# A change to a kernel

A Trainium2 kernel in Tile for eight cores. Each change is traced through the code before it is run; then its result is given, and at the end why.

## The inputs

From the reference program:

~~~python
kernel_name = 'mk_prb_d1_jaxref_r4_e6328b'
~~~

The reference program's inputs, by name, type and shape, before any split over the cores:

~~~text
L0_attn_x: bfloat16 [2, 2048, 256]
L0_attn_W_in: bfloat16 [256, 1024]
L0_attn_conv_w: bfloat16 [4, 1, 512]
L0_attn_conv_b: bfloat16 [512]
L0_attn_W_x: bfloat16 [512, 96]
L0_attn_W_dt: bfloat16 [64, 512]
L0_attn_b_dt: bfloat16 [512]
L0_attn_A_log: bfloat16 [512, 16]
L0_attn_D: bfloat16 [512]
L0_attn_W_out: bfloat16 [512, 256]
L0_ffn_gate_w: bfloat16 [15, 256]
L0_ffn_fc1_w: bfloat16 [15, 512, 256]
L0_ffn_fc1_b: bfloat16 [15, 512]
L0_ffn_geglu_mult: bfloat16 [15, 256]
L0_ffn_fc2_w: bfloat16 [15, 256, 256]
L0_ffn_fc2_b: bfloat16 [15, 256]
L0_ffn_s_fc1_w: bfloat16 [1024, 256]
L0_ffn_s_fc1_b: bfloat16 [1024]
L0_ffn_s_geglu_mult: bfloat16 [512]
L0_ffn_s_fc2_w: bfloat16 [256, 512]
L0_ffn_s_fc2_b: bfloat16 [256]
~~~

## The kernel

This version passes the check below.

~~~python
from contextlib import ExitStack
import numpy as np
import concourse.bass as bass
from concourse import mybir
BF = mybir.dt.bfloat16
F32 = mybir.dt.float32
ACT = mybir.ActivationFunctionType
ALU = mybir.AluOpType
ENG = mybir.EngineType
GROUPS = [list(range(8))]
ALL8 = ("core_a", "core_b", "hbm")
E = 15
NS = 16
def input_shard_spec():
    return {
        "L0_attn_A_log": (("core_b", "hbm"), None),
        "L0_ffn_fc1_w": (None, ("core_b", "hbm"), None),
        "L0_ffn_fc2_w": (None, ("core_b", "hbm"), None),
        "L0_ffn_s_fc1_w": (ALL8, None),
        "L0_ffn_s_fc2_w": (ALL8, None),
    }
def kernel(tc, ins, outs):
    nc = tc.nc
    with ExitStack() as ctx:
        ctx.enter_context(tc.manual_schedule(engines={ENG.PE, ENG.Activation, ENG.DVE, ENG.Pool, ENG.SP}))
        body(tc, nc, ins, outs, ctx)
def body(tc, nc, ins, outs, ctx):
    x = ins["L0_attn_x"]
    out = outs[0]
    const = ctx.enter_context(tc.sbuf_pool(name="const", bufs=1))
    dram = ctx.enter_context(tc.tile_pool(name="dram", bufs=1, space=bass.MemoryType.DRAM))
    accp = ctx.enter_context(tc.psum_pool(name="accp", bufs=1))
    psp = ctx.enter_context(tc.psum_pool(name="psp", bufs=4))
    yps = ctx.enter_context(tc.psum_pool(name="yps", bufs=2))
    ffp = ctx.enter_context(tc.sbuf_pool(name="ffp", bufs=3))
    cbp = ctx.enter_context(tc.sbuf_pool(name="cbp", bufs=4))
    ectx = ExitStack()
    early_pool = ectx.enter_context(tc.sbuf_pool(name="early_pool", bufs=1, side="right"))
    fctx = ExitStack()
    front = fctx.enter_context(tc.sbuf_pool(name="front", bufs=1))
    def ps(shape, dt, name):
        return psp.tile(shape, dt, name=name, tag="ps")
    def ps2(shape, dt, name):
        return yps.tile(shape, dt, name=name, tag="py")
    win = front.tile([128, 2, 512], BF, name="win")
    win2 = const.tile([128, 2, 512], BF, name="win2")
    s1r = front.tile([128, 256], BF, name="s1r")
    s2r = front.tile([32, 512], BF, name="s2r")
    gw = front.tile([15, 256], BF, name="gw")
    wx = front.tile([128, 4, 96], BF, name="wx")
    nc.sync.dma_start(out=s1r[:], in_=ins["L0_ffn_s_fc1_w"][:, :])
    nc.scalar.dma_start(out=gw[:], in_=ins["L0_ffn_gate_w"][:, :])
    ident = const.tile([128, 128], BF, name="ident")
    nc.gpsimd.memset(ident[:], 0.0)
    nc.gpsimd.affine_select(out=ident[:], in_=ident[:], compare_op=ALU.not_equal, fill=1.0,
                            base=0, pattern=[[-1, 128]], channel_multiplier=1)
    v1 = front.tile([56, 128], BF, name="v1")
    nc.gpsimd.dma_start(out=v1[0:16, :], in_=ins["L0_attn_conv_w"].rearrange("k o (m p) -> (k o m) p", p=128))
    nc.gpsimd.dma_start(out=v1[16:20, :], in_=ins["L0_attn_conv_b"].rearrange("(m p) -> m p", p=128))
    pid = nc.partition_id()
    q = pid % 4
    b = pid // 4
    xt = const.tile([128, 4, 256], BF, name="xt")
    xv = x.rearrange("b (c q p) d -> q b c p d", c=4, q=4)
    nc.sync.dma_start(out=xt[:], in_=xv[bass.ds(q, 1), bass.ds(b, 1)].rearrange("q b c p d -> p (q b c) d"))
    xh = front.tile([12, 256], BF, name="xh")
    xrows = x.rearrange("b t d -> (b t) d")
    r0 = b * 2048 + q * 128
    for c in range(4):
        rr = bass.ds((r0 + 4093) % 4096, 3) if c == 0 else bass.ds(r0 + (c * 512 - 3), 3)
        (nc.scalar if c < 2 else nc.gpsimd).dma_start(out=xh[3 * c:3 * c + 3, :], in_=xrows[rr, :])
    tab = np.ones((8, 12, 1), np.float32)
    tab[0, 0:3] = 0.0
    tab[4, 0:3] = 0.0
    masks = nc.inline_tensor(tab, name="halo_masks")
    hm = front.tile([12, 1], F32, name="hm")
    nc.scalar.dma_start(out=hm[:], in_=masks[bass.ds(pid, 1)].rearrange("a p o -> (a p) o"))
    nc.gpsimd.dma_start(out=v1[40:56, :], in_=ins["L0_ffn_geglu_mult"][bass.ds(b * 7, 8)].rearrange("e (m p) -> (e m) p", p=128))
    nc.gpsimd.dma_start(out=v1[20:24, :], in_=ins["L0_attn_b_dt"].rearrange("(m p) -> m p", p=128))
    nc.gpsimd.dma_start(out=v1[24:28, :], in_=ins["L0_attn_D"].rearrange("(m p) -> m p", p=128))
    nc.gpsimd.dma_start(out=v1[28:36, :], in_=ins["L0_ffn_s_fc1_b"].rearrange("(m p) -> m p", p=128))
    nc.gpsimd.dma_start(out=v1[36:40, :], in_=ins["L0_ffn_s_geglu_mult"].rearrange("(m p) -> m p", p=128))
    fc1r = front.tile([128, 8, 256], BF, name="fc1r")
    fc2r = front.tile([128, 4, 256], BF, name="fc2r")
    f1 = ins["L0_ffn_fc1_w"]
    f2 = ins["L0_ffn_fc2_w"]
    def load_half(hf):
        nc.sync.dma_start(out=fc1r[:, 4 * hf:4 * hf + 4, :], in_=f1[bass.ds(b * 7 + 4 * hf, 4)].rearrange("e r d -> r e d"))
        nc.sync.dma_start(out=fc2r[:, 2 * hf:2 * hf + 2, :],
                          in_=f2[bass.ds(b * 7 + 4 * hf, 4)].rearrange("e d f -> (e d) f").rearrange("(i p) f -> p i f", p=128))
    winv = ins["L0_attn_W_in"].rearrange("(k p) n -> p k n", p=128)
    nc.sync.dma_start(out=win[:], in_=winv[:, :, 0:512])
    nc.sync.dma_start(out=s2r[:], in_=ins["L0_ffn_s_fc2_w"][:, :])
    load_half(0)
    nc.sync.dma_start(out=wx[:], in_=ins["L0_attn_W_x"].rearrange("(m p) n -> p m n", p=128))
    wdt = front.tile([64, 512], BF, name="wdt")
    nc.sync.dma_start(out=wdt[:], in_=ins["L0_attn_W_dt"][:, :])
    alog = front.tile([128, NS], BF, name="alog")
    nc.sync.dma_start(out=alog[:], in_=ins["L0_attn_A_log"][:, :])
    v2 = front.tile([60, 128], BF, name="v2")
    nc.sync.dma_start(out=v2[:], in_=ins["L0_ffn_fc1_b"].rearrange("e (m p) -> (e m) p", p=128))
    wout = const.tile([128, 4, 256], BF, name="wout")
    nc.sync.dma_start(out=wout[:], in_=ins["L0_attn_W_out"].rearrange("(m p) n -> p m n", p=128))
    load_half(1)
    nc.sync.dma_start(out=win2[:], in_=winv[:, :, 512:1024])
    b2 = const.tile([16, 256], BF, name="b2")
    nc.sync.dma_start(out=b2[0:15, :], in_=ins["L0_ffn_fc2_b"][:, :])
    nc.sync.dma_start(out=b2[15:16, :], in_=ins["L0_ffn_s_fc2_b"].rearrange("(o n) -> o n", o=1))
    ex0 = front.tile([128, 1, 2, 4, 2, 128], BF, name="ex0")
    ex1 = early_pool.tile([128, 3, 2, 4, 2, 128], BF, name="ex1")
    nc.vector.memset(ex0[:], 0.0)
    nc.vector.memset(ex1[:], 0.0)
    st = front.tile([128, 5, 6], F32, name="st")
    mv = front.tile([128, 5, 2], F32, name="mv")
    rstd = front.tile([128, 4], F32, name="rstd")
    rsth = front.tile([12, 1], F32, name="rsth")
    xn = front.tile([128, 4, 256], BF, name="xn")
    xnh = front.tile([12, 256], BF, name="xnh")
    comb = const.tile([128, 4, 16], BF, name="comb")
    nc.vector.memset(comb[:, :, 15:16], 1.0)
    for c in range(4):
        nc.vector.bn_stats(out=st[:, c, :], in_=xt[:, c, :])
    for c in range(4):
        nc.vector.bn_aggr(out=mv[:, c, :], in_=st[:, c, :])
    nc.vector.tensor_scalar(out=rstd[:], in0=mv[:, 0:4, 1], scalar1=1e-5, scalar2=None, op0=ALU.add)
    nc.scalar.activation(out=rstd[:], in_=rstd[:], func=ACT.Sqrt)
    nc.vector.bn_stats(out=st[0:12, 4, :], in_=xh[:])
    nc.vector.reciprocal(out=rstd[:], in_=rstd[:])
    for c in range(4):
        nc.vector.tensor_scalar(out=xn[:, c, :], in0=xt[:, c, :], scalar1=mv[:, c, 0:1], scalar2=rstd[:, c:c + 1],
                                op0=ALU.subtract, op1=ALU.mult)
        if c == 0:
            nc.vector.bn_aggr(out=mv[0:12, 4, :], in_=st[0:12, 4, :])
        elif c == 1:
            nc.vector.tensor_scalar(out=rsth[:], in0=mv[0:12, 4, 1:2], scalar1=1e-5, scalar2=None, op0=ALU.add)
            nc.scalar.activation(out=rsth[:], in_=rsth[:], func=ACT.Sqrt)
    nc.vector.reciprocal(out=rsth[:], in_=rsth[:])
    nc.vector.tensor_tensor(out=rsth[:], in0=rsth[:], in1=hm[:], op=ALU.mult)
    nc.vector.tensor_scalar(out=xnh[:], in0=xh[:], scalar1=mv[0:12, 4, 0:1], scalar2=rsth[:],
                            op0=ALU.subtract, op1=ALU.mult)
    stage = [const.tile([128, 768], BF, name="stage%d" % i) for i in range(4)]
    wag = [const.tile([128, 8, 768], BF, name="wag%d" % i) for i in range(4)]
    stage_s = const.tile([128, 384], BF, name="stage_s")
    wag_s = const.tile([128, 8, 384], BF, name="wag_s")
    vt = const.tile([128, 56], F32, name="vt")
    mult = vt[:, 40:56].rearrange("p (e k) -> p k e", k=2)
    pss = ps([128, 384], BF, "pss")
    for k in range(2):
        nc.tensor.transpose(pss[:, k * 128:(k + 1) * 128], s1r[:, k * 128:(k + 1) * 128], ident[:])
    pg = ps2([128, 2, 16], BF, "pg")
    for k in range(2):
        nc.tensor.transpose(pg[:, k, 0:15], gw[:, k * 128:(k + 1) * 128], ident[0:15, 0:15])
    gT = front.tile([128, 2, 15], BF, name="gT")
    nc.scalar.copy(out=gT[:], in_=pg[:, :, 0:15])
    def piece_transposes(i):
        pp = ps2([128, 768], BF, "pp")
        for k in range(2):
            for e in range(2):
                o = (k * 2 + e) * 128
                nc.tensor.transpose(pp[:, o:o + 128], fc1r[:, 2 * i + e, k * 128:(k + 1) * 128], ident[:])
        for k in range(2):
            nc.tensor.transpose(pp[:, 512 + k * 128:640 + k * 128], fc2r[:, i, k * 128:(k + 1) * 128], ident[:])
        return pp
    def piece_store(i, pp):
        nc.vector.tensor_copy(out=stage[i][:, 0:512], in_=pp[:, 0:512])
        nc.vector.tensor_tensor(out=stage[i][:, 512:768].rearrange("p (k e f) -> p k e f", k=2, e=2),
                                in0=pp[:, 512:768].rearrange("p (k e f) -> p k e f", k=2, e=2),
                                in1=mult[:, :, 2 * i:2 * i + 2].unsqueeze(3).to_broadcast([128, 2, 2, 64]), op=ALU.mult)
    xnT = const.tile([128, 2, 4, 131], BF, name="xnT")
    pt = ps([128, 2, 4, 128], BF, "pt")
    for c in range(4):
        for k in range(2):
            nc.tensor.transpose(pt[:, k, c, :], xn[:, c, k * 128:(k + 1) * 128], ident[:])
    ph = ps2([128, 2, 4, 3], BF, "ph")
    for k in range(2):
        nc.tensor.transpose(ph[:, k, :, :].rearrange("p c t -> p (c t)"), xnh[:, k * 128:(k + 1) * 128], ident[0:12, 0:12])
    pv1 = ps2([128, 56], BF, "pv1")
    nc.tensor.transpose(pv1[:], v1[:], ident[0:56, 0:56])
    nc.scalar.copy(out=xnT[:, 1, :, 3:131], in_=pt[:, 1])
    nc.vector.tensor_copy(out=xnT[:, 0, :, 3:131], in_=pt[:, 0])
    nc.vector.tensor_copy(out=xnT[:, :, :, 0:3], in_=ph[:])
    nc.vector.tensor_copy(out=vt[:], in_=pv1[:])
    bcd = dram.tile([32, 4, 8, 128], BF, name="bcd")
    cbd = dram.tile([16, 512], BF, name="cbd")
    rx1 = dram.tile([128, 3, 8, 2, 128], BF, name="rx1")
    yrd = [dram.tile([128, 8, 128], BF, name="yrd%d" % c) for c in range(3)]
    rx0 = const.tile([128, 8, 2, 128], BF, name="rx0")
    yr3 = const.tile([128, 8, 128], BF, name="yr3")
    og = rx0[:].rearrange("p r a i -> p r (a i)")
    blocks = ExitStack()
    state = {}
    def open_block(n, shared):
        blocks.close()
        state["cc"] = blocks.enter_context(tc.collective(replica_groups=GROUPS, sems=n, shared_outs=shared))
        state["ids"] = iter(range(n))
    open_block(11, [bcd[:], rx0[:], rx1[:], wag_s[:]] + [t[:] for t in wag] + [t[:] for t in yrd])
    def send(dst, src, **pattern):
        cc = state["cc"]
        sem = cc.sems[next(state["ids"])]
        inc = cc.remote_dma_broadcast_einops(dst, src, remote_sem=sem, **pattern)
        cc.wait_inc(sem, inc, acquire=[dst])
    def send_weights(i):
        send(wag[i][:], stage[i][:], repeat="R p f -> S p R f")
    diag = front.tile([128, 16, 128], BF, name="diag")
    xs = front.tile([128, 4, 4, 131], BF, name="xs")
    u = const.tile([128, 4, 512], BF, name="u")
    sres = const.tile([128, 4, 512], BF, name="sres")
    for m in range(4):
        for k in range(4):
            i = k * 4 + m
            (nc.vector if m == 0 else nc.gpsimd).tensor_scalar(out=diag[:, i, :], in0=ident[:], scalar1=vt[:, i:i + 1],
                                                              scalar2=None, op0=ALU.mult)
    lg = const.tile([128, 4, 15], F32, name="lg")
    t8 = const.tile([128, 4, 8], F32, name="t8")
    nm = const.tile([128, 4], F32, name="nm")
    el = const.tile([128, 4, 15], F32, name="el")
    se = const.tile([128, 4], F32, name="se")
    den = const.tile([128, 4], F32, name="den")
    combf = const.tile([128, 4, 15], F32, name="combf")
    negA = const.tile([128, NS], F32, name="negA")
    def in_proj(m):
        for hh in range(2):
            pi = ps([128, 2, 131], F32, "pi")
            for k in range(2):
                nc.tensor.matmul(pi[:], win[:, k, m * 128:(m + 1) * 128], xnT[:, k, 2 * hh:2 * hh + 2, :],
                                 start=(k == 0), stop=(k == 1))
            if hh == 0 and m < 3:
                nc.scalar.copy(out=xs[:, m, 0:2, :], in_=pi[:])
            else:
                nc.vector.tensor_copy(out=xs[:, m, 2 * hh:2 * hh + 2, :], in_=pi[:])
    def conv(m):
        pc = ps([128, 4, 128], F32, "pc")
        for k in range(4):
            nc.tensor.matmul(pc[:], diag[:, k * 4 + m, :], xs[:, m, :, k:k + 128], start=(k == 0), stop=(k == 3))
        nc.scalar.activation(out=u[:, m, :], in_=pc[:].rearrange("p c t -> p (c t)"), func=ACT.Silu, bias=vt[:, 16 + m:17 + m])
    in_proj(0)
    for k in range(4):
        nc.tensor.transpose(pss[:, 256 + k * 32:288 + k * 32], s2r[:, k * 128:(k + 1) * 128], ident[0:32, 0:32])
    in_proj(1)
    nc.scalar.copy(out=stage_s[:, 0:256], in_=pss[:, 0:256])
    nc.vector.tensor_tensor(out=stage_s[:, 256:384].rearrange("p (k f) -> p k f", k=4),
                            in0=pss[:, 256:384].rearrange("p (k f) -> p k f", k=4),
                            in1=vt[:, 36:40].unsqueeze(2).to_broadcast([128, 4, 32]), op=ALU.mult)
    send(wag_s[:], stage_s[:], repeat="R p f -> S p R f")
    in_proj(2)
    conv(0)
    in_proj(3)
    conv(1)
    px = ps2([96, 512], F32, "px")
    for m in range(2, 4):
        conv(m)
        nc.tensor.matmul(px[:], wx[:, m - 2, :], u[:, m - 2, :], start=(m == 2), stop=False)
    for m in range(2, 4):
        nc.tensor.matmul(px[:], wx[:, m, :], u[:, m, :], start=False, stop=(m == 3))
    xdbl = front.tile([96, 512], BF, name="xdbl")
    nc.vector.tensor_copy(out=xdbl[0:64], in_=px[0:64])
    nc.vector.tensor_copy(out=xdbl[64:96], in_=px[64:96])
    send(bcd[:], xdbl[64:96, :].rearrange("n (c i) -> n c i", c=4), repeat="R n c i -> S n c R i")
    pds = []
    for m in range(4):
        pd = ps([128, 512], F32, "pd")
        nc.tensor.matmul(pd[:], wdt[:, m * 128:(m + 1) * 128], xdbl[0:64, :], start=True, stop=True)
        pds.append(pd)
    for lo, hi in ((0, 1), (1, 4)):
        for m in range(4):
            nc.scalar.activation(out=(ex1 if lo else ex0)[:, :, bass.ds(b, 1), m, 0, :].rearrange("p c o i -> p (c o) i"), in_=pds[m][:, lo * 128:hi * 128].rearrange("p (c i) -> p c i", i=128),
                                 func=ACT.Softplus, bias=vt[:, 20 + m:21 + m])
    plg = ps2([128, 4, 16], F32, "plg")
    for c in range(4):
        for k in range(2):
            nc.tensor.matmul(plg[:, c, 0:15], xnT[:, k, c, 3:131], gT[:, k, :], start=(k == 0), stop=(k == 1))
    nc.vector.tensor_copy(out=lg[:], in_=plg[:, :, 0:15])
    for c in range(4):
        nc.vector.max(out=t8[:, c, :], in_=lg[:, c, :])
    nc.vector.tensor_scalar(out=nm[:], in0=t8[:, :, 0], scalar1=-1.0, scalar2=None, op0=ALU.mult)
    uv = u[:].rearrange("p m (c i) -> p c m i", c=4)
    def finish_ex(c):
        e = (ex0[:, 0] if c == 0 else ex1[:, c - 1])[:, bass.ds(b, 1)].rearrange("p o m a i -> p (o m) a i")
        nc.vector.tensor_tensor(out=e[:, :, 1, :], in0=e[:, :, 0, :], in1=uv[:, c], op=ALU.mult)
    finish_ex(0)
    send(rx0[:], ex0[:, 0].rearrange("p b m a i -> p (b m) a i"), rearrange="R p S a i -> S p R a i")
    for i in range(4):
        piece_store(i, piece_transposes(i))
        if i:
            finish_ex(i)
    pv2 = ps2([128, 60], BF, "pv2")
    nc.tensor.transpose(pv2[:], v2[:], ident[0:60, 0:60])
    fb = const.tile([128, 60], F32, name="fb")
    nc.vector.tensor_copy(out=fb[:], in_=pv2[:])
    wod = const.tile([128, 4, 256], BF, name="wod")
    for m in range(4):
        nc.gpsimd.tensor_scalar(out=wod[:, m, :], in0=wout[:, m, :], scalar1=vt[:, 24 + m:25 + m], scalar2=None, op0=ALU.mult)
    nc.scalar.activation(out=negA[:], in_=alog[:], func=ACT.Exp)
    nc.vector.tensor_scalar(out=negA[:], in0=negA[:], scalar1=-1.0, scalar2=None, op0=ALU.mult)
    for c in range(4):
        nc.scalar.activation(out=el[:, c, :], in_=lg[:, c, :], func=ACT.Exp, bias=nm[:, c:c + 1], accum_out=se[:, c:c + 1])
    acc = accp.tile([128, 4, 256], F32, name="acc")
    def routing():
        for c in range(4):
            nc.vector.scalar_tensor_tensor(out=combf[:, c, :], in0=lg[:, c, :], scalar=t8[:, c, 2:3], in1=el[:, c, :],
                                           op0=ALU.is_ge, op1=ALU.mult, accum_out=den[:, c:c + 1])
        nc.vector.scalar_tensor_tensor(out=den[:], in0=se[:], scalar=1e-20, in1=den[:], op0=ALU.mult, op1=ALU.add)
        nc.vector.reciprocal(out=den[:], in_=den[:])
        nc.vector.tensor_tensor(out=comb[:, :, 0:15], in0=combf[:], in1=den[:].unsqueeze(2).to_broadcast([128, 4, 15]), op=ALU.mult)
        pcb = ps2([16, 4, 128], BF, "pcb")
        for c in range(4):
            nc.tensor.transpose(pcb[:, c, :], comb[:, c, :], ident[:])
        cbT = const.tile([16, 512], BF, name="cbT")
        nc.vector.tensor_copy(out=cbT[:], in_=pcb[:].rearrange("e c t -> e (c t)"))
        nc.gpsimd.dma_start(out=cbd[:], in_=cbT[:])
        for c in range(4):
            nc.tensor.matmul(acc[:, c, :], cbT[:, c * 128:(c + 1) * 128], b2[:], start=(c % 2 == 0), stop=False, skip_group_check=True)
    def wslot(e):
        hf, i = (0, e) if e < 7 else (1, e - 7)
        return wag[i // 2], 0, hf, i % 2
    def w1(e, mm, k):
        t, off, hf, i = wslot(e)
        o = off + (k * 2 + i) * 128
        return t[:, hf * 4 + mm, o:o + 128]
    def w2(e, k):
        t, off, hf, i = wslot(e)
        o = off + 512 + (k * 2 + i) * 64
        return t[:, hf * 4:hf * 4 + 4, o:o + 64]
    class Unit:
        def __init__(self, lw1, lw2, bias, e):
            self.lw1, self.lw2, self.bias, self.e = lw1, lw2, bias, e
        def load(self):
            if self.e is not None:
                self.cb = cbp.tile([128, 512], BF, name="cb")
                nc.sync.dma_start(out=self.cb[:], in_=cbd[self.e:self.e + 1, :].to_broadcast([128, 512]))
        def fc1(self):
            self.gl = (ffp.tile([128, 2, 512], BF, name="gl", bufs=2) if self.i % 7 < 2
                       else ffp2.tile([128, 2, 512], BF, name="gl", bufs=5))
            self.xh = (ffp if self.i % 4 < 2 else ffp2).tile([128, 2, 512], BF, name="fxh", bufs=2)
            for part, dst, func in ((2, self.gl, ACT.Gelu), (0, self.xh, ACT.Identity)):
                for j in range(2):
                    p = ps([128, 4, 128], F32, "pf")
                    for k in range(2):
                        nc.tensor.matmul(p[:], self.lw1(part + j, k), xnT[:, k, :, 3:131], start=(k == 0), stop=(k == 1))
                    nc.scalar.activation(out=dst[:, j, :], in_=p[:].rearrange("p c t -> p (c t)"), func=func, bias=self.bias(part + j))
        def mul(self):
            nc.vector.tensor_tensor(out=self.gl[:], in0=self.gl[:], in1=self.xh[:], op=ALU.mult)
        def weigh(self):
            if self.e is not None:
                eng = nc.vector if self.last else nc.gpsimd
                eng.tensor_tensor(out=self.gl[:], in0=self.gl[:], in1=self.cb[:].unsqueeze(1).to_broadcast([128, 2, 512]), op=ALU.mult)
        def fc2(self):
            nr = 8 if self.e is None else 4
            for c in range(4):
                for j in range(2):
                    nc.tensor.matmul(acc[:, c, :].rearrange("p (r d) -> p r d", r=nr), self.gl[:, j, c * 128:(c + 1) * 128],
                                     self.lw2(j), start=False, stop=False, skip_group_check=True)
    units = []
    for s in range(2):
        units.append(Unit(lambda mm, k, s=s: wag_s[:, (mm // 2) * 4 + 2 * s + mm % 2, k * 128:(k + 1) * 128],
                          lambda k, s=s: wag_s[:, :, 256 + (2 * s + k) * 32:256 + (2 * s + k) * 32 + 32],
                          lambda mm, s=s: vt[:, 28 + (mm // 2) * 4 + 2 * s + mm % 2:29 + (mm // 2) * 4 + 2 * s + mm % 2], None))
    for e in (0, 1, 7, 8, 2, 3, 9, 10, 4, 5, 11, 12, 6, 13, 14):
        units.append(Unit(lambda mm, k, e=e: w1(e, mm, k), lambda k, e=e: w2(e, k),
                          lambda mm, e=e: fb[:, e * 4 + mm:e * 4 + mm + 1], e))
    fctx.close()
    bcp = ctx.enter_context(tc.sbuf_pool(name="bcp", bufs=3, reuse_waits="tile"))
    scp = ctx.enter_context(tc.sbuf_pool(name="scp", bufs=4, reuse_waits="tile"))
    dap = ctx.enter_context(tc.sbuf_pool(name="dap", bufs=1, reuse_waits="tile"))
    dlp = ctx.enter_context(tc.sbuf_pool(name="dlp", bufs=2, reuse_waits="tile"))
    ND = 5
    dabuf = [dap.tile([128, 4, 512], F32, name="da%d" % i) for i in range(ND)]
    for t in dabuf:
        nc.gpsimd.memset(t[:, :, 0:1], 0.0)
    hin = const.tile([128, NS], BF, name="hin")
    hlast = const.tile([128, NS], BF, name="hlast")
    d0 = [None] + [const.tile([128, NS], F32, name="d0_%d" % i) for i in range(1, 4)]
    b4 = b * 4
    S = 16
    bcs = {}
    ccs = {}
    dls = {}
    das = {}
    hs = {}
    pys = {}
    ysb = dlp.tile([128, 2, 4, 128], BF, name="ys", bufs=1)
    nc.gpsimd.memset(ysb[:], 0.0)
    def load_row(s, name, o):
        c, g = s // 4, s % 4
        t = bcp.tile([128, 4, 512], BF, name=name)
        nc.sync.dma_start(out=t[:].rearrange("p n (r i) -> p n r i", r=4),
                          in_=bcd[o + 4 * g:o + 4 * g + 4, c, bass.ds(b4, 4), :].unsqueeze(0).to_broadcast([128, 4, 4, 128]))
        return t
    def load_b(s):
        bcs[s] = load_row(s, "bb", 0)
    def load_c(s):
        ccs[s] = load_row(s, "cm", 16)
    def pick(c):
        dl = dlp.tile([128, 512], BF, name="dl")
        du = dlp.tile([128, 512], BF, name="du")
        for a, t in ((0, dl), (1, du)):
            tv = t[:].rearrange("p (r i) -> p r i", r=4)
            if c == 0:
                nc.vector.tensor_copy(out=tv, in_=rx0[:, bass.ds(b4, 4), a, :])
            else:
                nc.sync.dma_start(out=tv, in_=rx1[:, c - 1, bass.ds(b4, 4), a, :])
        dls[c] = (dl, du)
    def exps(s):
        c, g = s // 4, s % 4
        da = dabuf[s % ND]
        for i in range(4):
            n = 4 * g + i
            nc.scalar.activation(out=da[:, i, 1:512], in_=dls[c][0][:, 1:512], func=ACT.Exp, scale=negA[:, n:n + 1])
        das[s] = da
    def carry_decay(c):
        nc.gpsimd.tensor_tensor(out=d0[c][:], in0=negA[:], in1=dls[c][0][:, 0:1].to_broadcast([128, NS]), op=ALU.mult)
        nc.scalar.activation(out=d0[c][:], in_=d0[c][:], func=ACT.Exp)
    def binput(s):
        bb = bcs[s]
        nc.vector.tensor_tensor(out=bb[:], in0=bb[:], in1=dls[s // 4][1][:].unsqueeze(1).to_broadcast([128, 4, 512]), op=ALU.mult)
    def scan(s):
        c, g = s // 4, s % 4
        bb = bcs[s]
        h = scp.tile([128, 4, 512], BF, name="h")
        hs[s] = h
        da = das[s]
        if s in (0, S - 1):
            for i in range(4):
                nc.vector.tensor_tensor_scan(out=h[:, i, :], data0=da[:, i, :], data1=bb[:, i, :],
                                             initial=0.0, op0=ALU.mult, op1=ALU.add)
                if s == S - 1 and i == 1:
                    obs_send(2, 3, wag[0])
        else:
            nc.vector.tensor_tensor_scan(out=h[:].rearrange("p n t -> p (n t)"), data0=da[:].rearrange("p n t -> p (n t)"),
                                         data1=bb[:].rearrange("p n t -> p (n t)"), initial=0.0, op0=ALU.mult, op1=ALU.add)
    def seed(s):
        if 4 <= s < S:
            n = 4 * (s % 4)
            nc.vector.tensor_tensor(out=bcs[s][:, :, 0], in0=bcs[s][:, :, 0], in1=hin[:, n:n + 4], op=ALU.add)
    def hsave(s):
        c, g = s // 4, s % 4
        if s + 1 < S:
            binput(s + 1)
        if c < 3:
            nc.vector.tensor_copy(out=hlast[:, 4 * g:4 * g + 4], in_=hs[s][:, :, 511])
    def hc(s):
        h, cm = hs[s], ccs[s]
        if 4 <= s + 2 < S:
            c, n = (s + 2) // 4, 4 * ((s + 2) % 4)
            nc.gpsimd.tensor_tensor(out=hin[:, n:n + 4], in0=hlast[:, n:n + 4], in1=d0[c][:, n:n + 4], op=ALU.mult)
        if s < S - 1:
            nc.gpsimd.tensor_tensor(out=h[:], in0=h[:], in1=cm[:], op=ALU.mult)
        else:
            nc.gpsimd.tensor_tensor(out=h[:, 0:2], in0=h[:, 0:2], in1=cm[:, 0:2], op=ALU.mult)
            nc.vector.tensor_tensor(out=h[:, 2:4], in0=h[:, 2:4], in1=cm[:, 2:4], op=ALU.mult)
    def ysum(s):
        c, g = s // 4, s % 4
        if g == 0:
            pys[c] = ps2([128, 512], F32, "py")
        for i in range(4):
            nc.tensor.matmul(pys[c][:], ident[:], hs[s][:, i, :], start=(g == 0 and i == 0), stop=(g == 3 and i == 3))
    yss = {}
    def ycopy(c):
        yss[c] = ysb
        nc.scalar.copy(out=ysb[:, bass.ds(b, 1)].rearrange("p o r i -> p (o r) i"), in_=pys[c][:].rearrange("p (r i) -> p r i", r=4))
    def ysend(c):
        send((yr3 if c == 3 else yrd[c])[:], yss[c][:].rearrange("p d r i -> p (d r) i"), rearrange="R p S i -> S p R i")
    ygs = {}
    def ygload(c):
        ygs[c] = dlp.tile([128, 4, 128], BF, name="yg", bufs=1)
        if c < 3:
            nc.sync.dma_start(out=ygs[c][:], in_=yrd[c][:, bass.ds(b4, 4), :])
    def ygate(c):
        yg = ygs[c]
        src = yr3[:, bass.ds(b4, 4), :] if c == 3 else yg[:]
        nc.vector.tensor_tensor(out=yg[:], in0=src, in1=sres[:, :, c * 128:(c + 1) * 128], op=ALU.mult)
        for m in range(4):
            nc.tensor.matmul(acc[:, c, :], yg[:, m, :], wout[:, m, :], start=False, stop=(m == 3), skip_group_check=True)
    outv = out.rearrange("b (c q p) d -> c p b q d", c=4, q=4)
    def obs_send(c0, c1, land):
        n = c1 - c0
        obs = dlp.tile([128, 2, 256], BF, name="obs", bufs=1)
        dst = land[:].rearrange("p r f -> p (r f)")[:, 0:2048 * n].rearrange("p (r f) -> p r f", r=8)
        nc.vector.tensor_tensor(out=obs[:, 0:n], in0=acc[:, c0:c1, :], in1=xt[:, c0:c1, :], op=ALU.add)
        send(dst, obs[:, 0:n].rearrange("p c f -> p (c f)"), repeat="R p f -> S p R f")
        for c in range(c0, c1):
            for bb_ in range(2):
                nc.sync.dma_start(out=outv[c, :, bb_], in_=dst[:, 4 * bb_:4 * bb_ + 4, (c - c0) * 256:(c - c0 + 1) * 256])
    def residual_gate():
        for m in range(4):
            pr = ps([128, 4, 128], F32, "pr")
            for k in range(2):
                nc.tensor.matmul(pr[:], win2[:, k, m * 128:(m + 1) * 128], xnT[:, k, :, 3:131], start=(k == 0), stop=(k == 1))
            nc.scalar.activation(out=sres[:, m, :], in_=pr[:].rearrange("p c t -> p (c t)"), func=ACT.Silu)
    def skip_path():
        nc.vector.tensor_tensor(out=u[:], in0=u[:], in1=sres[:], op=ALU.mult)
        for c in range(4):
            for m in range(4):
                nc.tensor.matmul(acc[:, c, :], u[:, m, c * 128:(c + 1) * 128], wod[:, m, :], start=False, stop=False, skip_group_check=True)
    for i, un in enumerate(units):
        un.last = i >= 14
        un.i = i
    fc1_at = {0: [0, 1], 2: [2, 3], 3: [4, 5], 5: [6], 7: [7, 8], 8: [9, 10], 9: [11], 11: [12, 13], 12: [14, 15, 16]}
    exp_at = {1: [2, 3, 4, 5], 4: [6, 7, 8, 9], 8: [10, 11, 12, 13], 12: [14, 15]}
    load_b(0)
    load_c(0)
    load_b(1)
    load_b(2)
    load_c(1)
    pick(0)
    binput(0)
    exps(0)
    exps(1)
    def merge(i):
        units[i].mul()
        units[i].weigh()
    late = {2: [0, 1], 4: [2, 3], 5: [4, 5], 7: [6], 8: [7, 8], 9: [9, 10], 11: [11, 12], 12: [13, 14], 13: [15, 16]}
    summed = [0]
    def ysum_to(n):
        while summed[0] < n:
            ysum(summed[0])
            summed[0] += 1
    for s in range(S):
        seed(s)
        scan(s)
        hsave(s)
        if s in (8, 11, 13):
            ysend({8: 0, 11: 1, 13: 2}[s])
        hc(s)
        if s == 0:
            units[0].fc1()
            routing()
            units[1].fc1()
        if s >= 2:
            ysum_to(s - 1)
            for t in (s - 2, s - 1) if s < 7 or s >= 13 else (s - 2,):
                for i in late.pop(t, ()):
                    units[i].fc2()
        if s in (5, 9):
            ycopy(s // 9)
        if s:
            for i in fc1_at.get(s, ()):
                units[i].fc1()
        if s >= 12:
            ysum_to(s)
        if s == 12:
            ycopy(2)
        if s == 0:
            send(rx1[:], ex1[:].rearrange("p c b m a i -> p c (b m) a i"), rearrange="R p c S a i -> S p c R a i")
            send_weights(0)
            ectx.close()
            ffp2 = ctx.enter_context(tc.sbuf_pool(name="ffp2", bufs=1, side="right", reuse_waits="tile"))
        if s == 1:
            pick(1)
        for t in exp_at.get(s, ()):
            exps(t)
        if s in (1, 4, 8):
            carry_decay({1: 1, 4: 2, 8: 3}[s])
        if s == 1:
            residual_gate()
        if s >= 11:
            for i in fc1_at.get(s, ()):
                units[i].load()
        for i in late.get(s, ()):
            merge(i)
        if s == 5:
            skip_path()
        if s == S - 2:
            obs_send(0, 2, wag[1])
        if s in (11, 13, 14):
            ygate({11: 0, 13: 1, 14: 2}[s])
        if s == 13:
            open_block(4, [wag[0][:], wag[1][:], rx0[:], yr3[:]])
        if s in (3, 7):
            pick((s + 1) // 4 + 1)
        if s in (2, 4, 6):
            send_weights(s // 2)
        if s + 3 < S:
            load_b(s + 3)
        if s + 2 < S:
            load_c(s + 2)
        if s < 11:
            for i in fc1_at.get(s, ()):
                units[i].load()
        if s in (10, 12, 13):
            ygload({10: 0, 12: 1, 13: 2}[s])
    ysum(S - 1)
    ycopy(3)
    ysend(3)
    ygload(3)
    ygate(3)
    ob = dlp.tile([128, 256], BF, name="ob", bufs=1)
    nc.vector.tensor_tensor(out=ob[:], in0=acc[:, 3, :], in1=xt[:, 3, :], op=ALU.add)
    send(og, ob[:], repeat="R p f -> S p R f")
    for bb_ in range(2):
        nc.scalar.dma_start(out=outv[3, :, bb_], in_=og[:, 4 * bb_:4 * bb_ + 4, :])
    blocks.close()
~~~

## The check

Each version is built for the chip and then run in the instruction-level simulator with its race detector on. The run must end, and the outputs must be finite and agree with the reference within bounds. A version can fail by a data race, a semaphore race, a deadlock, NaN or inf, wrong values, a read of memory that it has not written, or a refusal by the build. The simulator fills memory that was never written with NaN and refuses most reads of bytes that still belong to an earlier tile. Tile gives a tile its slot at its first write; tiles of one tag take their slots in the order in which the code first writes them, while other ready work may be reordered; a deadlock over slots is found when the kernel is built.

## Change 1, to the kernel above

~~~diff
--- before.py
+++ after.py
@@ -108,8 +108,6 @@
     nc.sync.dma_start(out=b2[15:16, :], in_=ins["L0_ffn_s_fc2_b"].rearrange("(o n) -> o n", o=1))
     ex0 = front.tile([128, 1, 2, 4, 2, 128], BF, name="ex0")
     ex1 = early_pool.tile([128, 3, 2, 4, 2, 128], BF, name="ex1")
-    nc.vector.memset(ex0[:], 0.0)
-    nc.vector.memset(ex1[:], 0.0)
     st = front.tile([128, 5, 6], F32, name="st")
     mv = front.tile([128, 5, 2], F32, name="mv")
     rstd = front.tile([128, 4], F32, name="rstd")
@@ -144,6 +142,9 @@
     wag_s = const.tile([128, 8, 384], BF, name="wag_s")
     vt = const.tile([128, 56], F32, name="vt")
     mult = vt[:, 40:56].rearrange("p (e k) -> p k e", k=2)
+    pw = ps([128, 128], F32, "pw")
+    for i in range(34):
+        nc.tensor.matmul(pw[:], ident[:], ident[:], start=True, stop=True)
     pss = ps([128, 384], BF, "pss")
     for k in range(2):
         nc.tensor.transpose(pss[:, k * 128:(k + 1) * 128], s1r[:, k * 128:(k + 1) * 128], ident[:])
@@ -263,7 +264,7 @@
         pds.append(pd)
     for lo, hi in ((0, 1), (1, 4)):
         for m in range(4):
-            nc.scalar.activation(out=(ex1 if lo else ex0)[:, :, bass.ds(b, 1), m, 0, :].rearrange("p c o i -> p (c o) i"), in_=pds[m][:, lo * 128:hi * 128].rearrange("p (c i) -> p c i", i=128),
+            nc.scalar.activation(out=(ex1 if lo else ex0)[:, :, 0, m, 0, :], in_=pds[m][:, lo * 128:hi * 128].rearrange("p (c i) -> p c i", i=128),
                                  func=ACT.Softplus, bias=vt[:, 20 + m:21 + m])
     plg = ps2([128, 4, 16], F32, "plg")
     for c in range(4):
@@ -275,8 +276,9 @@
     nc.vector.tensor_scalar(out=nm[:], in0=t8[:, :, 0], scalar1=-1.0, scalar2=None, op0=ALU.mult)
     uv = u[:].rearrange("p m (c i) -> p c m i", c=4)
     def finish_ex(c):
-        e = (ex0[:, 0] if c == 0 else ex1[:, c - 1])[:, bass.ds(b, 1)].rearrange("p o m a i -> p (o m) a i")
-        nc.vector.tensor_tensor(out=e[:, :, 1, :], in0=e[:, :, 0, :], in1=uv[:, c], op=ALU.mult)
+        e = ex0[:, 0] if c == 0 else ex1[:, c - 1]
+        nc.vector.tensor_tensor(out=e[:, 0, :, 1, :], in0=e[:, 0, :, 0, :], in1=uv[:, c], op=ALU.mult)
+        nc.vector.tensor_copy(out=e[:, 1], in_=e[:, 0])
     finish_ex(0)
     send(rx0[:], ex0[:, 0].rearrange("p b m a i -> p (b m) a i"), rearrange="R p S a i -> S p R a i")
     for i in range(4):
@@ -290,10 +292,6 @@
     wod = const.tile([128, 4, 256], BF, name="wod")
     for m in range(4):
         nc.gpsimd.tensor_scalar(out=wod[:, m, :], in0=wout[:, m, :], scalar1=vt[:, 24 + m:25 + m], scalar2=None, op0=ALU.mult)
-    nc.scalar.activation(out=negA[:], in_=alog[:], func=ACT.Exp)
-    nc.vector.tensor_scalar(out=negA[:], in0=negA[:], scalar1=-1.0, scalar2=None, op0=ALU.mult)
-    for c in range(4):
-        nc.scalar.activation(out=el[:, c, :], in_=lg[:, c, :], func=ACT.Exp, bias=nm[:, c:c + 1], accum_out=se[:, c:c + 1])
     acc = accp.tile([128, 4, 256], F32, name="acc")
     def routing():
         for c in range(4):
@@ -380,14 +378,14 @@
     pys = {}
     ysb = dlp.tile([128, 2, 4, 128], BF, name="ys", bufs=1)
     nc.gpsimd.memset(ysb[:], 0.0)
-    def load_row(s, name, o):
+    def load_row(s, name, o, eng=nc.sync):
         c, g = s // 4, s % 4
         t = bcp.tile([128, 4, 512], BF, name=name)
-        nc.sync.dma_start(out=t[:].rearrange("p n (r i) -> p n r i", r=4),
+        eng.dma_start(out=t[:].rearrange("p n (r i) -> p n r i", r=4),
                           in_=bcd[o + 4 * g:o + 4 * g + 4, c, bass.ds(b4, 4), :].unsqueeze(0).to_broadcast([128, 4, 4, 128]))
         return t
     def load_b(s):
-        bcs[s] = load_row(s, "bb", 0)
+        bcs[s] = load_row(s, "bb", 0, nc.scalar if s == 0 else nc.sync)
     def load_c(s):
         ccs[s] = load_row(s, "cm", 16)
     def pick(c):
@@ -419,12 +417,14 @@
         h = scp.tile([128, 4, 512], BF, name="h")
         hs[s] = h
         da = das[s]
-        if s in (0, S - 1):
+        if s in (0, S - 2, S - 1):
             for i in range(4):
                 nc.vector.tensor_tensor_scan(out=h[:, i, :], data0=da[:, i, :], data1=bb[:, i, :],
                                              initial=0.0, op0=ALU.mult, op1=ALU.add)
                 if s == S - 1 and i == 1:
                     obs_send(2, 3, wag[0])
+                if s == S - 2 and i == 1:
+                    obs_send(0, 2, wag[1])
         else:
             nc.vector.tensor_tensor_scan(out=h[:].rearrange("p n t -> p (n t)"), data0=da[:].rearrange("p n t -> p (n t)"),
                                          data1=bb[:].rearrange("p n t -> p (n t)"), initial=0.0, op0=ALU.mult, op1=ALU.add)
@@ -472,15 +472,21 @@
         for m in range(4):
             nc.tensor.matmul(acc[:, c, :], yg[:, m, :], wout[:, m, :], start=False, stop=(m == 3), skip_group_check=True)
     outv = out.rearrange("b (c q p) d -> c p b q d", c=4, q=4)
+    held = []
     def obs_send(c0, c1, land):
         n = c1 - c0
         obs = dlp.tile([128, 2, 256], BF, name="obs", bufs=1)
         dst = land[:].rearrange("p r f -> p (r f)")[:, 0:2048 * n].rearrange("p (r f) -> p r f", r=8)
         nc.vector.tensor_tensor(out=obs[:, 0:n], in0=acc[:, c0:c1, :], in1=xt[:, c0:c1, :], op=ALU.add)
         send(dst, obs[:, 0:n].rearrange("p c f -> p (c f)"), repeat="R p f -> S p R f")
+        if c1 < 3:
+            store(c0, c1, dst, nc.sync)
+        else:
+            held.append((c0, c1, dst, nc.gpsimd))
+    def store(c0, c1, dst, eng):
         for c in range(c0, c1):
             for bb_ in range(2):
-                nc.sync.dma_start(out=outv[c, :, bb_], in_=dst[:, 4 * bb_:4 * bb_ + 4, (c - c0) * 256:(c - c0 + 1) * 256])
+                eng.dma_start(out=outv[c, :, bb_], in_=dst[:, 4 * bb_:4 * bb_ + 4, (c - c0) * 256:(c - c0 + 1) * 256])
     def residual_gate():
         for m in range(4):
             pr = ps([128, 4, 128], F32, "pr")
@@ -498,8 +504,12 @@
     fc1_at = {0: [0, 1], 2: [2, 3], 3: [4, 5], 5: [6], 7: [7, 8], 8: [9, 10], 9: [11], 11: [12, 13], 12: [14, 15, 16]}
     exp_at = {1: [2, 3, 4, 5], 4: [6, 7, 8, 9], 8: [10, 11, 12, 13], 12: [14, 15]}
     load_b(0)
+    nc.scalar.activation(out=negA[:], in_=alog[:], func=ACT.Exp)
+    nc.vector.tensor_scalar(out=negA[:], in0=negA[:], scalar1=-1.0, scalar2=None, op0=ALU.mult)
+    for c in range(4):
+        nc.scalar.activation(out=el[:, c, :], in_=lg[:, c, :], func=ACT.Exp, bias=nm[:, c:c + 1], accum_out=se[:, c:c + 1])
+    load_b(1)
     load_c(0)
-    load_b(1)
     load_b(2)
     load_c(1)
     pick(0)
@@ -558,10 +568,11 @@
                 units[i].load()
         for i in late.get(s, ()):
             merge(i)
+        if s == 13:
+            for i in late.pop(13):
+                units[i].fc2()
         if s == 5:
             skip_path()
-        if s == S - 2:
-            obs_send(0, 2, wag[1])
         if s in (11, 13, 14):
             ygate({11: 0, 13: 1, 14: 2}[s])
         if s == 13:
@@ -579,9 +590,13 @@
                 units[i].load()
         if s in (10, 12, 13):
             ygload({10: 0, 12: 1, 13: 2}[s])
+    pw = ps([128, 512], F32, "pw")
+    for i in range(7):
+        nc.tensor.matmul(pw[:], ident[:], u[:, 0, :], start=True, stop=True)
     ysum(S - 1)
     ycopy(3)
     ysend(3)
+    store(*held[0])
     ygload(3)
     ygate(3)
     ob = dlp.tile([128, 256], BF, name="ob", bufs=1)
~~~

### Trace

1. The diff, in order.
 - Two memsets of `ex0` and `ex1` go.
 - `pw` [128,128] F32 joins tag `ps`, with 34 matmuls.
 - Softplus writes half 0 instead of half `b`.
 - `finish_ex` writes half 0 and copies it to half 1.
 - The `negA` and `el` exps move below `load_b(0)`, past `fctx.close()`.
 - `load_b(0)` goes to the scalar queue, and `load_c(0)` follows `load_b(1)`.
 - `scan(14)` becomes four scans with `obs_send(0, 2, wag[1])` after the second.
 - The store for chunk 2 is held and issued from gpsimd after `ysend(3)`.
 - `fc2` of units 15 and 16 moves from s=14 to s=13.
 - A second `pw` [128,512] F32 gets 7 matmuls.

2. Are `ex0` and `ex1` fully written without the memsets? Each is [128, c, 2, 4, 2, 128]. For m=0..3 Softplus writes `[:, :, 0, m, 0, :]`. `finish_ex(c)` writes `e[:, 0, :, 1, :]` as [128,4,128] from `uv[:, c]`, the same shape, and `tensor_copy(out=e[:, 1], in_=e[:, 0])` fills the other half. `finish_ex(0)` precedes the `rx0` send. Chunks 1 to 3 are finished in the piece loop, before the `rx1` send at s=0. No byte is left unwritten.

3. Do the values survive? S = (b m), so destination core 4·b'+m receives slice m of every sender. A receiver reads only rows `bass.ds(b4, 4)` of `rx0` or `rx1`, which come from senders of its own batch. For those senders the half at its S holds their real data, by the write or the copy. The former zeros sat in rows that are never picked.

4. First `pw`: [128,128] F32 is 512 B, one bank of four. `ident` is bf16 in SBUF, written by Pool before, and every matmul has `start=True`. Does the fifth `ps` tile block? Order is pw, pss, pt, pi, pi, pi. `pw` has no access after its last matmul, while `pss` lives until its copies after `in_proj(1)`. At the second `pi` the slot of `pw` is available, and at the third that of `pt`, whose two reads precede `in_proj(0)`. `pss` therefore still occupies just one slot and nothing waits on it early.

5. The moved exps: `el` reads `lg` and `nm` and writes `el` and `se`, all in `const`. `routing()` at s=0 is later, and so is `exps(0)`, which needs `negA`. `alog` however is `front.tile([128, NS], ...)`, and `fctx.close()` stands above the new read. Can its bytes be overwritten first?

6. Offsets in `front` by first write: s1r 512, gw 512, v1 256, xh 512, hm 4 (32 if padded), win 2048, s2r 1024, fc1r 4096, fc2r 2048, wx 768, wdt 1024. This puts `alog` near byte 12832. If the next pool starts at the same base, `bcp` has three 4096-byte `bb` slots at 0 to 12287 and three `cm` slots from 12288. `scp` takes 16 KiB after that, so `dap` begins at 40 KiB, beyond the roughly 29 KiB of `front`. The Pool memsets of `dabuf` and `ysb` therefore miss `alog`.

7. Before the read, only `load_b(0)` writes in that range, at 0 to 4095. The first overlap is `load_c(0)` at 12288 to 16383. The diff places it after `in_=alog[:], func=ACT.Exp`, so it is a write after a read that has already been traced. `bcp` was opened with `reuse_waits="tile"`, so its wait is for the tiles it overlaps, and a tile's release depends on all its accessors, this exp among them. On that reading the data is intact and the SP load waits for ACT. The packing, and whether a read of a tile after its pool closes is refused, are in lines not printed.

8. Could this lock? `load_b(0)` precedes the exp on ACT. Were its slot to wait for `alog`, it would wait for a later instruction of its own queue. With per-tile waits the first `bb` slot covers tiles whose readers all come earlier, so no cycle forms. The `bcd` arrival that ACT waits for rests on peers' `xdbl` sends, issued earlier.

9. Tail: is `acc[:, 0:2]` complete at `scan(14)`? At s=13 `late.get(13)` merges 15 and 16, then `late.pop(13)` runs both `fc2`, and `ygate(1)` follows. At s=14 `late.pop(13, ())` returns the empty tuple, so nothing is added twice. Chunks 0 and 1 fill bank 0 of `acc` (2·256·4 = 2048 B); `ygate(2)` writes bank 1. The DVE read follows every PE write of its bank.

10. Semaphores: the first block sends wag_s, bcd, rx0, rx1, four weights and three y chunks, 11 in all, the last at s=13 before `open_block(4, ...)`. The second has obs(0,2), obs(2,3), y3 and `og`: four. `wag[0]` and `wag[1]` feed experts 0 to 3 and 7 to 10, units 2 to 9, whose `fc2` ended before s=13. Units 15 and 16 read `wag[3]`. The landing buffers are free when the block opens.

11. `obs` has one slot. The write in `scan(15)` waits for the first send, whose input was ready in `scan(14)`; the remaining scans are not needed for it. The early SP stores block no load: `load_c(15)` and `ygload(2)` were issued at s=13.

12. Held store: `c1 < 3` stores chunks 0 and 1 on sync. (2,3) is appended in `scan(15)` and used as `held[0]`. Its source is `wag[0]` in SBUF and its target DRAM, without cast, legal from gpsimd. Nothing else lands in `wag[0]` afterwards. The last `pw` reads `u`, a `const` tile, and fills one bank.

13. Weighing: data, counts and order hold in the printed lines. The riskiest access is the read of `alog` after its pool closed. What closes it is the position of `load_c(0)` after the exp together with `reuse_waits="tile"` on `bcp`. A refusal of that late read by the build or the simulator remains a real possibility. The forecast is a narrow pass.

Verdict before the run: it passes the check (chance of passing: 54 in 100).

### Result

The version deadlocked.

~~~text
concourse.bass_interp.DeadlockException: Deadlock detected!
Core 0, ins I-485, BassTilePoolBoundary (release boundary of pool front) from kernel.py::359 deadlocked waiting for instruction I-517, InstActivation from kernel.py::507 to complete in instruction I-485
Core 0, ins I-485, BassTilePoolBoundary (release boundary of pool front) from kernel.py::359 deadlocked waiting for instruction I-1515, BassTileRelease from test.py::541 to start in instruction I-485
Core 0, ins I-486, BassTilePoolBoundary (alloc boundary of pool bcp) from kernel.py::360 deadlocked waiting for instruction I-485, BassTilePoolBoundary (release boundary of pool front) from kernel.py::359 to start in instruction I-486
Core 0, ins I-489, BassTilePoolBoundary (alloc boundary of pool scp) from kernel.py::361 deadlocked waiting for instruction I-485, BassTilePoolBoundary (release boundary of pool front) from kernel.py::359 to start in instruction I-489
Core 0, ins I-516, InstDMACopy from kernel.py::384 deadlocked waiting for instruction I-486, BassTilePoolBoundary (alloc boundary of pool bcp) from kernel.py::360 to complete in instruction I-516
Core 0, ins I-517, InstActivation from kernel.py::507 deadlocked waiting for instruction I-516, InstDMACopy from kernel.py::384 to start in instruction I-517
Core 0, ins I-518, InstTensorScalarPtr from kernel.py::508 deadlocked waiting for instruction I-517, InstActivation from kernel.py::507 to complete in instruction I-518
Core 0, ins I-519, InstActivation from kernel.py::510 deadlocked waiting for instruction I-517, InstActivation from kernel.py::507 to start in instruction I-519
Core 0, ins I-520, InstActivation from kernel.py::510 deadlocked waiting for instructi
~~~

## Trying a fix

The message, cut in its last line, shows a cycle. I-485, the release boundary of `front` (line 359, `fctx.close()`), waits for I-517, the exp that reads `alog` (line 507), and for I-1515, a tile release, likely that of `alog`. I-486, the alloc boundary of `bcp` (line 360), waits for I-485. I-516, the DMA of `load_b(0)` (line 384), waits for I-486. I-517 follows I-516 on the scalar queue, so it never starts. The change set this off by moving the exp below `load_b(0)`, past the close. I-518 to I-520 only queue behind it. One cure puts the last read of `front` before its close. The `negA` scaling and `el` exps touch only `const` tiles and can stay; moving the exp only above `load_b(0)` would still read a closed pool's tile.

~~~diff
--- before.py
+++ after.py
@@ -357,4 +357,5 @@
         units.append(Unit(lambda mm, k, e=e: w1(e, mm, k), lambda k, e=e: w2(e, k),
                           lambda mm, e=e: fb[:, e * 4 + mm:e * 4 + mm + 1], e))
+    nc.scalar.activation(out=negA[:], in_=alog[:], func=ACT.Exp)
     fctx.close()
     bcp = ctx.enter_context(tc.sbuf_pool(name="bcp", bufs=3, reuse_waits="tile"))
@@ -505,5 +506,4 @@
     exp_at = {1: [2, 3, 4, 5], 4: [6, 7, 8, 9], 8: [10, 11, 12, 13], 12: [14, 15]}
     load_b(0)
-    nc.scalar.activation(out=negA[:], in_=alog[:], func=ACT.Exp)
     nc.vector.tensor_scalar(out=negA[:], in0=negA[:], scalar1=-1.0, scalar2=None, op0=ALU.mult)
     for c in range(4):
~~~

The exp now precedes both the close and the scalar DMA, so the boundary of `front` waits only for earlier work and `bcp` can open. No other printed read of a `front` tile follows the close. No tile, send or semaphore is added. `load_b(0)` still holds ACT until `bcd` arrives, but peers send that earlier. The remaining risk is a hidden fault in the reordered tail, where the place of `obs_send(0, 2, wag[1])` and the held gpsimd store are new; their counts and order hold. Chance of passing: 86 in 100.

The patched version passed the check.

The pass bears out the cycle and shows that the later parts of the change, run together, hide no second fault in this check. It does not prove that every `front` read must precede the close, since a read between the close and `load_b(0)` was not run, nor was the patched version run on a chip. For the check, the patch cures the fault; it gives up only the later place of the `alog` exp.

## Why change 1 failed

The deciding rule comes from the message: in this build the whole pool is released at one boundary, which waits for the last use of its tiles, and the first write of a pool opened in the freed space waits for that boundary. `reuse_waits="tile"` on `bcp` did not avoid it. In the kernel before the change the exp stood above `fctx.close()` and `load_b(0)` went out on `nc.sync`, so no arc led back. The cycle shown needs both moves: the exp past the close, and `load_b(0)` ahead of it on the scalar queue.

On a chip. The build stops while the instructions are being ordered, so no program exists and nothing reaches a chip.

The trace in hindsight. Step 8 put the right question, whether `load_b(0)` would wait for a later instruction of its own queue. It then closed it with "With per-tile waits the first `bb` slot covers tiles whose readers all come earlier". That rested on step 7's reading of `reuse_waits="tile"`, assumed from the name, and on step 6's guessed packing; with a pool-wide release the place of `alog` inside `front` does not matter.

Step 7 treated the moved read as a danger to data, where the `load_c(0)` order seemed to save it; the order that mattered was `load_b(0)` before the exp. Step 13 ranked a refusal of the late read as the risk, left the deadlock out and said that order holds, which the cycle contradicts.

Step 4 holds on the slots of tag `ps`, and steps 9 to 12 hold on the tail: the patched version keeps both and passes.

To carry over. When a read of a tile moves past the closing of its pool, list what precedes that read on its engine's queue; if any of it writes a pool opened in the freed space, or waits for such a write on another engine, that write can wait for the release, the release for the read, and the read for that write.
